# A change to a kernel

A Trainium2 kernel in Tile for eight cores. Each change is traced through the code before it is run; then its result is given, and at the end why.

## The inputs

From the reference program:

~~~python
kernel_name = 'mk_prb_d2_jaxref_r8_5742ad'
~~~

The reference program's inputs, by name, type and shape, before any split over the cores:

~~~text
L0_attn_X: bfloat16 [2, 1024, 512]
L0_attn_Wq: bfloat16 [512, 512]
L0_attn_Wk: bfloat16 [512, 128]
L0_attn_Wv: bfloat16 [512, 128]
L0_attn_Wo: bfloat16 [512, 512]
L0_ffn_W: bfloat16 [512, 512]
L0_ffn_bias: bfloat16 [512]
L0_ffn_A: bfloat16 [16, 16, 512]
L0_ffn_Bf: bfloat16 [16, 512, 16]
L0_ffn_coeffs: bfloat16 [16]
L0_ffn_scales: bfloat16 [16]
L1_attn_bv_q: bfloat16 [4, 128]
L1_attn_bv_k: bfloat16 [4, 128]
L1_attn_bv_v: bfloat16 [4, 128]
L1_ffn_router_w: bfloat16 [512, 16]
L1_ffn_router_b: bfloat16 [16]
L1_ffn_router_bias: bfloat16 [16]
L1_ffn_ew1: bfloat16 [16, 512, 128]
L1_ffn_eb1: bfloat16 [16, 128]
L1_ffn_ew2: bfloat16 [16, 512, 128]
L1_ffn_eb2: bfloat16 [16, 128]
L1_ffn_ew3: bfloat16 [16, 128, 512]
L1_ffn_eb3: bfloat16 [16, 512]
L1_ffn_sw1: bfloat16 [512, 256]
L1_ffn_sb1: bfloat16 [256]
L1_ffn_sw2: bfloat16 [512, 256]
L1_ffn_sb2: bfloat16 [256]
L1_ffn_sw3: bfloat16 [256, 512]
L1_ffn_sb3: bfloat16 [512]
~~~

## The kernel

This version passes the check below. Parts that the changes do not touch are left out, as marked.

~~~python
from contextlib import ExitStack
import ml_dtypes
import numpy as np
import concourse.bass as bass
from concourse import mybir
F32 = mybir.dt.float32
BF16 = mybir.dt.bfloat16
I32 = mybir.dt.int32
ALU = mybir.AluOpType
ACTF = mybir.ActivationFunctionType
AX = mybir.AxisListType
GROUPS = [list(range(8))]
NEG = -1.0e30
SHIFT = 300.0
def input_shard_spec():
    eight = ("core_a", "core_b", "hbm")
    return {"L0_ffn_W": (eight, None), "L0_ffn_Bf": (None, eight, None)}
def _tables():
    j = np.arange(64)
    inv = 1.0 / 10000.0 ** (np.arange(8, dtype=np.float32) / 8)
    rope = np.zeros((8, 2, 128, 32), np.float32)
    small = np.zeros((8, 2, 128, 16), np.float32)
    diag = np.zeros((8, 128, 32), np.float32)
    p = np.arange(128)
    for r in range(8):
        for g in range(2):
# ... lines 27 to 33 left out
            key = np.tile(np.arange(8), 2)
# ... lines 35 to 52 left out
    return (
        np.ascontiguousarray(rope.transpose(0, 2, 1, 3)).reshape(8, 128, 64),
        masks.astype(bf),
        ident.astype(bf),
        er,
        bones.reshape(128, 256).astype(bf),
        iota,
    )
def kernel(tc, ins, outs):
    nc = tc.nc
    out = outs[0]
    pe, dve, act, pool, sp = nc.tensor, nc.vector, nc.scalar, nc.gpsimd, nc.sync
    tabs = [nc.inline_tensor(a, name=f"tab{i}") for i, a in enumerate(_tables())]
    rope_t, mask_t, ident_t, er_t, bones_t, iota_t = tabs
    ET = mybir.EngineType
    with ExitStack() as ctx:
        cst = ctx.enter_context(tc.tile_pool(name="cst", bufs=1))
        wk = ctx.enter_context(tc.tile_pool(name="wk", bufs=2))
        pp = ctx.enter_context(tc.tile_pool(name="pp", bufs=5))
        psS = ctx.enter_context(tc.tile_pool(name="psS", bufs=2, space=bass.MemoryType.PSUM))
        psM = ctx.enter_context(tc.tile_pool(name="psM", bufs=2, space=bass.MemoryType.PSUM))
        psO = ctx.enter_context(tc.tile_pool(name="psO", bufs=1, space=bass.MemoryType.PSUM))
        psY = ctx.enter_context(tc.tile_pool(name="psY", bufs=1, space=bass.MemoryType.PSUM))
        ctx.enter_context(tc.manual_schedule(engines={ET.PE, ET.DVE, ET.Activation, ET.SP, ET.Pool}))
        pid = nc.sync.partition_id()
        def sb(shape, dt, name, tag=None, bufs=1):
            return cst.tile(shape, dt, name=name, tag=tag or name, bufs=bufs)
        early = tc.tile_pool(name="early", bufs=1)
        ea = early.__enter__()
        late = []
        def eb(shape, dt, name, tag=None, bufs=1):
            return ea.tile(shape, dt, name=name, tag=tag or name, bufs=bufs)
        def lb(shape, dt, name, tag=None, bufs=1):
            if not late:
                early.__exit__(None, None, None)
                late.append(ctx.enter_context(tc.tile_pool(name="late", bufs=1, reuse_waits="tile")))
            return late[0].tile(shape, dt, name=name, tag=tag or name, bufs=bufs)
        def mtile(shape, dt):
            return psM.tile(shape, dt, name="m", tag="m")
        heavy = []
        def load(out_ap, in_ap, depth=None):
            ins_ = sp.dma_start(out=out_ap, in_=in_ap)
            if depth:
                if len(heavy) >= depth:
                    tc.add_manual_dep(
                        ins_.ins, heavy[-depth].ins.name,
                        mybir.DependencyInfo(mybir.DependencyClass.Sync, mybir.DependencyReason.DATA), reason="queue depth")
                heavy.append(ins_)
            return ins_
        xq = [eb([128, 512], BF16, f"xq{g}") for g in range(2)]
        xr = ins["L0_attn_X"][:, :, :].rearrange("b (i r) d -> r b i d", r=8)
        ident = sb([128, 128], BF16, "ident")
        wkv = eb([128, 2, 4, 128], BF16, "wkv")
        rope = eb([128, 64], F32, "rope")
        wq = eb([128, 4, 512], BF16, "wq")
        maskb = sb([128, 64], BF16, "maskb")
        idhalf = sb([128, 128], BF16, "idhalf")
        def load_x(g):
            for b in range(2):
                sp.dma_start(
                    out=xq[g][64 * b : 64 * b + 64, :], in_=xr[bass.ds(pid, 1), b, 64 * g : 64 * g + 64, :].rearrange("o i d -> (o i) d"))
        act.dma_start(out=ident[:], in_=ident_t[:, :])
        load_x(0)
        act.dma_start(out=wkv[:, 0], in_=ins["L0_attn_Wk"][:, :].rearrange("(p k) n -> p k n", k=4))
        act.dma_start(out=wkv[:, 1], in_=ins["L0_attn_Wv"][:, :].rearrange("(p k) n -> p k n", k=4))
        load_x(1)
        sp.dma_start(out=wq[:], in_=ins["L0_attn_Wq"][:, :].rearrange("(p k) n -> p k n", k=4))
        sp.dma_start(out=rope[:], in_=rope_t[bass.ds(pid, 1), :, :].rearrange("o p f -> (o p) f"))
        sp.dma_start(out=maskb[:], in_=mask_t[bass.ds(pid, 1), :, :].rearrange("o p f -> (o p) f"))
        qs = [eb([128, 2, 4, 4, 32], BF16, f"qs{g}") for g in range(2)]
        ks = [eb([128, 8, 32], BF16, f"ks{g}") for g in range(2)]
        vp = [sb([128, 2, 4, 8, 32], BF16, f"vp{g}") for g in range(2)]
        nhalf = sb([128, 1], F32, "nhalf")
        btile = sb([1, 18, 2, 128], BF16, "btile")
        ones1 = sb([1, 128], BF16, "ones1")
        b3 = sb([32, 512], BF16, "b3")
        ones = sb([128, 1], BF16, "ones")
        gm = [sb([128, 8], F32, f"gm{g}") for g in range(2)]
        gt = [sb([128, 32], BF16, f"gt{g}") for g in range(2)]
        pool.memset(nhalf[:], -0.5)
        half = sb([128, 1], BF16, "half")
        pool.memset(half[:], 0.5)
        def clear_kq(g):
            dve.memset(ks[g][:], 0.0)
            dve.memset(ks[g][:, :, 16:17], 1.0)
            dve.memset(qs[g][:], 0.0)
        def clear_v(g, eng):
            eng.memset(vp[g][:], 0.0)
            eng.memset(vp[g][:, :, :, :, 16:17], 1.0)
        clear_kq(0)
        kz = eb([128, 2, 4, 16], BF16, "kz")
        wz = sb([128, 512], BF16, "wz")
        dve.memset(wz[:], 0.0)
        def warm(n):
            wp = psS.tile([128, 2, 512], F32, name="S", tag="S")
            for i in range(n):
                pe.matmul(wp[:, i % 2, :], wz[:, 0:128], wz[:], start=True, stop=True, skip_group_check=True)
        def dm(n, place="Y"):
            wp = (psY if place == "Y" else psO).tile([128, 512], F32, name="dm", tag=place)
            for i in range(n):
                pe.matmul(wp[:], wz[:, 0:128], wz[:], start=True, stop=True, skip_group_check=True)
        warm(14)
        dve.memset(kz[:], 0.0)
        clear_v(0, dve)
        clear_kq(1)
        pool.memset(ones[:], 1.0)
        for g in range(2):
            pool.memset(gm[g][:], -3.0e38)
            pool.memset(gt[g][:], 0.0)
            pool.memset(gt[g][:, 16:17], 1.0)
        pool.memset(ones1[:], 1.0)
        pool.memset(b3[:], 0.0)
        pool.tensor_tensor(out=idhalf[:], in0=ident[:], in1=half[:].to_broadcast([128, 128]), op=ALU.mult)
        xn = [eb([128, 512], BF16, f"xn{g}") for g in range(2)]
        xnT = [eb([128, 4, 128], BF16, f"xnT{g}") for g in range(2)]
        vown = [eb([128, 128], BF16, f"vown{g}") for g in range(2)]
        kown = [eb([128, 2, 128], BF16, f"kown{g}") for g in range(2)]
        kg = [eb([128, 8, 2, 128], BF16, f"kg{g}") for g in range(2)]
        vg = [eb([128, 8, 128], BF16, f"vg{g}") for g in range(2)]
        kr = [sb([128, 2, 2, 4, 8, 16], BF16, f"kr{g}") for g in range(2)]
        qT0 = [eb([128, 2, 4, 128], BF16, f"qT0{g}") for g in range(2)]
        qT = [sb([128, 2, 4, 128], BF16, f"qT{g}") for g in range(2)]
        cmax = [eb([128, 8, 4], F32, f"cmax{g}") for g in range(2)]
        xF = [sb([128, 512], F32, f"xF{g}") for g in range(2)]
        x1 = [sb([128, 512], F32, f"x1{g}") for g in range(2)]
        def ln_bn(x_ap, name):
            st = wk.tile([128, 6], F32, name=name + "_st")
            dve.bn_stats(out=st[:], in_=x_ap)
            return st
        def ln_rs(st, name):
            mv = wk.tile([128, 2], F32, name=name + "_mv")
            dve.bn_aggr(out=mv[:], in_=st[:])
            ve = wk.tile([128, 1], F32, name=name + "_ve")
            dve.tensor_scalar(out=ve[:], in0=mv[:, 1:2], scalar1=1e-5, scalar2=None, op0=ALU.add)
            rs = wk.tile([128, 1], F32, name=name + "_rs")
            pool.tensor_tensor(out=rs[:], in0=ve[:], in1=nhalf[:], op=ALU.pow)
            return mv, rs
        def ln_stats(x_ap, name):
            return ln_rs(ln_bn(x_ap, name), name)
        def ln_apply(x_ap, out_ap, mv, rs):
            dve.tensor_scalar(out=out_ap, in0=x_ap, scalar1=mv[:, 0:1], scalar2=rs[:], op0=ALU.subtract, op1=ALU.mult)
        def xn_transpose(g):
            tp = mtile([128, 4, 128], BF16)
            xv = xn[g][:].rearrange("p (c k) -> p k c", k=4)
            for c in range(4):
                pe.transpose(tp[:, c, :], xv[:, c, :], ident[:])
            act.copy(out=xnT[g][:], in_=tp[:])
        def do_rope(src, n, g, outs4, name, hold=None):
            cosA = rope[:, 32 * g : 32 * g + 16]
            sinA = rope[:, 32 * g + 16 : 32 * g + 32]
            t1 = ea.tile([128, n, 16], F32, name=name + "_t1", tag="rt1", bufs=2)
            t2 = ea.tile([128, n, 16], F32, name=name + "_t2", tag="rt2", bufs=2)
            s3 = src.rearrange("p (h d) -> p h d", d=16)
            dve.tensor_tensor(out=t1[:], in0=s3, in1=cosA.unsqueeze(1).to_broadcast([128, n, 16]), op=ALU.mult)
            dve.tensor_tensor(out=t2[:, :, 0:8], in0=s3[:, :, 8:16], in1=sinA[:, 0:8].unsqueeze(1).to_broadcast([128, n, 8]), op=ALU.mult)
            dve.tensor_tensor(out=t2[:, :, 8:16], in0=s3[:, :, 0:8], in1=sinA[:, 8:16].unsqueeze(1).to_broadcast([128, n, 8]), op=ALU.mult)
            if hold is not None:
                hold.append(lambda: outs4(t1, t2))
                return
            outs4(t1, t2)
        def kv_proj(g):
            kv = mtile([128, 2, 128], F32)
            for n in range(2):
                for c in range(4):
                    pe.matmul(kv[:, n, :], xnT[g][:, c, :], wkv[:, n, c, :], start=(c == 0), stop=(c == 3))
            return kv
        def k_rope(g, kv):
            def fin(t1, t2):
                dve.tensor_tensor(out=ks[g][:, :, 0:16], in0=t1[:], in1=t2[:], op=ALU.add)
            do_rope(kv[:, 0, :], 8, g, fin, "rk")
            act.copy(out=vown[g][:], in_=kv[:, 1, :])
        def k_transpose(g):
            tp = mtile([128, 2, 128], BF16)
            for h in range(2):
                pe.transpose(tp[:, h, :], ks[g][:, 4 * h : 4 * h + 4, :].rearrange("p k d -> p (k d)"), ident[:])
            act.copy(out=kown[g][:], in_=tp[:])
        def kv_gather(g):
            with tc.collective(replica_groups=GROUPS, shared_outs=[kg[g][:], vg[g][:]], sems=2) as cc:
                i1 = cc.remote_dma_broadcast_einops(
                    kg[g][:].rearrange("p r h i -> p r (h i)"), kown[g][:].rearrange("p h i -> p (h i)"),
                    remote_sem=cc.sems[0], repeat="R p f -> S p R f")
                i2 = cc.remote_dma_broadcast_einops(
                    vg[g][:], vown[g][:], remote_sem=cc.sems[1], repeat="R (k r) f -> S (R r) k f", sizes={"r": 16})
                cc.wait_inc(cc.sems[0], i1, acquire=[kg[g][:]])
                cc.wait_inc(cc.sems[1], i2, acquire=[vg[g][:]])
        def k_unpack(g, b, hs=(0, 1)):
            for h in hs:
                dve.tensor_copy(
                    out=kr[g][:, b, h].rearrange("p k r i -> p r k i"),
                    in_=kg[g][:, :, h, 64 * b : 64 * b + 64].rearrange("p r (k i) -> p r k i", k=4))
        def v_unpack(g):
            dve.tensor_copy(
                out=vp[g][:, :, :, :, 0:16].rearrange("p b k h d -> p (b k) h d"),
                in_=vg[g][:].rearrange("p k (h d) -> p k h d", d=16))
        def q_transpose(g, dst, h, eng):
            tp = mtile([128, 4, 128], BF16)
            for gg in range(4):
                pe.transpose(tp[:, gg, :], qs[g][:, h, gg, :, :].rearrange("p s d -> p (s d)"), ident[:])
            if eng is act:
                act.copy(out=dst[:, h], in_=tp[:])
            else:
                dve.tensor_copy(out=dst[:, h], in_=tp[:])
        def q_proj(g):
            qp = (psO, psY)[g].tile([128, 512], F32, name="qp", tag="OY"[g])
            for c in range(4):
                pe.matmul(qp[:], xnT[g][:, c, :], wq[:, c, :], start=(c == 0), stop=(c == 3))
            return qp
        def q_rope(g, qp, hold=None):
            def fin(t1, t2):
                for h in range(2):
                    o4 = qs[g][:, h, :, :, 0:16].rearrange("p g s d -> p s g d")
                    a4 = t1[:, 16 * h : 16 * h + 16, :].rearrange("p (s g) d -> p s g d", s=4)
                    b4 = t2[:, 16 * h : 16 * h + 16, :].rearrange("p (s g) d -> p s g d", s=4)
                    dve.tensor_tensor(out=o4, in0=a4, in1=b4, op=ALU.add)
            do_rope(qp[:], 32, g, fin, "rq", hold)
        def first_keys():
            for s in range(4):
                rows = slice(32 * s, 32 * s + 32)
                dve.tensor_copy(
                    out=kz[rows, :, s, :].rearrange("p h (b r) -> p h b r", b=2),
                    in_=kg[0][rows, :, :, :].rearrange("p r h (b i) -> p h b r i", b=2)[:, :, :, :, 0])
        def shift_scores(g):
            S = mtile([128, 8, 64], F32)
            pe.matmul(
                S[:].rearrange("p a (s k) -> p (a s) k", s=4), ident[:],
                maskb[:, 16 * g : 16 * g + 16].unsqueeze(1).to_broadcast([128, 32, 16]),
                start=True, stop=False, skip_group_check=True)
            for hg in range(8):
                pe.matmul(
                    S[:, hg, :], qT0[g][:, hg // 4, hg % 4, :], kz[:, hg // 4].rearrange("p s k -> p (s k)"),
                    start=False, stop=True, skip_group_check=True)
            return S
        def shift_write(g, h, S):
            hs = slice(4 * h, 4 * h + 4)
            dve.tensor_reduce(
                out=cmax[g][:, hs], in_=S[:, hs].rearrange("p a (s k) -> p a s k", s=4), axis=AX.X, op=ALU.max)
            dve.tensor_scalar(
                out=qs[g][:, h, :, :, 16], in0=cmax[g][:, hs], scalar1=SHIFT, scalar2=-1.0, op0=ALU.add, op1=ALU.mult)
        ws = eb([64, 512], BF16, "ws")
        load(ws[:], ins["L0_ffn_W"][:, :])
        bfs = eb([64, 16, 16], BF16, "bfs")
        load(bfs[:], ins["L0_ffn_Bf"][:, :, :].rearrange("e o r -> o e r"))
        amat = eb([128, 2, 512], BF16, "amat")
        load(amat[:], ins["L0_ffn_A"][:, :, :].rearrange("(c e) r d -> (e r) c d", c=2))
        er = eb([16, 256], F32, "er")
        load(er[:], er_t[:, :])
        cw = eb([16, 2], BF16, "cw")
        load(cw[:, 0:1], ins["L0_ffn_coeffs"][:].unsqueeze(1))
        load(cw[:, 1:2], ins["L0_ffn_scales"][:].unsqueeze(1))
        biasB = eb([128, 512], BF16, "biasB")
        load(biasB[:], ins["L0_ffn_bias"][:].partition_broadcast(128))
        wfo = eb([128, 4, 64], BF16, "wfo")
        wfg = eb([128, 8, 4, 64], BF16, "wfg")
        wer = eb([128, 2], F32, "wer")
        bft = eb([128, 2, 64], BF16, "bft")
        def ffn_a():
            wps = mtile([128, 2], F32)
            for c in range(2):
                pe.matmul(wps[:, c : c + 1], er[:, c * 128 : (c + 1) * 128], cwf[:], start=True, stop=True)
            dve.tensor_copy(out=wer[:], in_=wps[:])
        def ffn_b():
            tpb = mtile([128, 2, 64], BF16)
            for c in range(2):
                pe.transpose(tpb[:, c, :], bfs[:, 8 * c : 8 * c + 8, :].rearrange("o e r -> o (e r)"), ident[0:64, 0:64])
            for c in range(2):
                dve.tensor_scalar(out=bft[:, c, :], in0=tpb[:, c, :], scalar1=wer[:, c : c + 1], scalar2=None, op0=ALU.mult)
# ... lines 319 to 330 left out
                return
            dve.tensor_copy(out=wfo[:], in_=wf[:])
            with tc.collective(replica_groups=GROUPS, shared_outs=[wfg[:]], sems=1) as cc:
                i1 = cc.remote_dma_broadcast_einops(
                    wfg[:].rearrange("p r d o -> p r (d o)"), wfo[:].rearrange("p d o -> p (d o)"),
                    remote_sem=cc.sems[0], repeat="R p f -> S p R f")
                cc.wait_inc(cc.sems[0], i1, acquire=[wfg[:]])
        def ffn_x(g, half):
            fp = mtile([128, 256], F32)
            cs = slice(256 * half, 256 * half + 256)
            for c in range(4):
                pe.matmul(fp[:].rearrange("p (r o) -> p r o", r=4), xnT[g][:, c, :], wfg[:, 4 * half : 4 * half + 4, c, :], start=(c == 0), stop=(c == 3))
            dve.tensor_tensor(out=xF[g][:, cs], in0=fp[:], in1=xF[g][:, cs], op=ALU.add)
        bn0 = ln_bn(xq[0][:], "ln0")
        mv0, rs0 = ln_rs(bn0, "ln0")
        bn1 = ln_bn(xq[1][:], "ln0")
        ln_apply(xq[0][:], xn[0][:], mv0, rs0)
        mv1, rs1 = ln_rs(bn1, "ln0")
        xn_transpose(0)
        ln_apply(xq[1][:], xn[1][:], mv1, rs1)
        kv0 = kv_proj(0)
        k_rope(0, kv0)
        xn_transpose(1)
        qp0 = q_proj(0)
        k_transpose(0)
        kv_gather(0)
        q_rope(0, qp0)
        kv1 = kv_proj(1)
        k_rope(1, kv1)
        qp1 = q_proj(1)
        warm(2)
        q_transpose(0, qT0[0], 0, act)
        q_transpose(0, qT0[0], 1, act)
        k_transpose(1)
        warm(3)
        first_keys()
        k_unpack(0, 0, (0,))
        S0 = shift_scores(0)
        kv_gather(1)
        later = []
        q_rope(1, qp1, later)
        warm(2)
        shift_write(0, 0, S0)
        q_transpose(0, qT[0], 0, act)
        shift_write(0, 1, S0)
        q_transpose(0, qT[0], 1, act)
        later[0]()
        k_unpack(0, 0, (1,))
        v_unpack(0)
        k_unpack(0, 1)
        clear_v(1, pool)
        cwf = eb([16, 1], F32, "cwf")
        pool.tensor_tensor(out=cwf[:], in0=cw[:, 0:1], in1=cw[:, 1:2], op=ALU.mult)
        for g in range(2):
            pool.tensor_tensor(out=xF[g][:], in0=xq[g][:], in1=biasB[:], op=ALU.add)
        gate_u = eb([1, 16], BF16, "gate_u")
        sp.dma_start(out=gate_u[:], in_=kg[1][0:1, 7, 0, 0:16])
        D = 4
        wo = sb([128, 4, 512], BF16, "wo")
        load(wo[:], ins["L0_attn_Wo"][:, :].rearrange("(k p) n -> p k n", p=128), D)
        bvB = eb([128, 512], BF16, "bvB")
        load(bvB[:], ins["L1_attn_bv_v"][:, :].rearrange("h d -> (h d)").partition_broadcast(128), D)
        bvT = eb([128, 3, 4], BF16, "bvT")
        for n, nm in enumerate(("q", "k", "v")):
            load(bvT[:, n, :], ins["L1_attn_bv_" + nm][:, :].rearrange("h d -> d h"), D)
        rw = sb([128, 4, 16], BF16, "rw")
        load(rw[:], ins["L1_ffn_router_w"][:, :].rearrange("(p k) n -> p k n", k=4), D)
        rbB = sb([128, 2, 16], BF16, "rbB")
        load(rbB[:, 0, :], ins["L1_ffn_router_b"][:].partition_broadcast(128), D)
        load(rbB[:, 1, :], ins["L1_ffn_router_bias"][:].partition_broadcast(128), D)
        iota = sb([1, 16], F32, "iota")
        load(iota[:], iota_t[:, :], D)
        for n, (ebn, sbn) in enumerate((("L1_ffn_eb1", "L1_ffn_sb1"), ("L1_ffn_eb2", "L1_ffn_sb2"))):
            load(btile[:, 0:16, n, :], ins[ebn][:, :].unsqueeze(0), D)
            load(btile[:, 16:18, n, :], ins[sbn][:].rearrange("(o t i) -> o t i", o=1, t=2), D)
        load(b3[0:16, :], ins["L1_ffn_eb3"][:, :], D)
        load(b3[16:17, :], ins["L1_ffn_sb3"][:].unsqueeze(0), D)
        sw12 = sb([128, 2, 4, 256], BF16, "sw12")
        for n, nm in enumerate(("sw1", "sw2")):
            load(sw12[:, n], ins["L1_ffn_" + nm][:, :].rearrange("(p k) i -> p k i", k=4), D)
        sw3 = sb([128, 2, 512], BF16, "sw3")
        load(sw3[:], ins["L1_ffn_sw3"][:, :].rearrange("(e i) o -> i e o", e=2), D)
        w12 = sb([128, 16, 2, 4, 128], BF16, "w12")
        w3 = sb([128, 16, 512], BF16, "w3")
        for ep in range(8):
            e2 = slice(2 * ep, 2 * ep + 2)
            for n, nm in enumerate(("ew1", "ew2")):
                load(w12[:, e2, n], ins["L1_ffn_" + nm][e2, :, :].rearrange("e (p k) i -> p e k i", k=4), D)
            load(w3[:, e2, :], ins["L1_ffn_ew3"][e2, :, :].rearrange("e i o -> i e o"), D)
        al = eb([128, 3, 4], F32, "al")
        vbB = sb([128, 4, 128], BF16, "vbB")
        qk = sb([128, 4], F32, "qk")
        ab = eb([128, 12], BF16, "ab")
        onesq = eb([128, 128], BF16, "onesq")
        pool.memset(onesq[:], 1.0)
        def bind_0():
            dve.scalar_tensor_tensor(
                out=ab[:], in0=bvT[:].rearrange("p n h -> p (n h)"), scalar=-1.0, in1=bvT[:].rearrange("p n h -> p (n h)"), op0=ALU.mult, op1=ALU.max)
        def bind_a():
            ap_ = mtile([128, 12], F32)
            pe.matmul(ap_[:], onesq[:], ab[:], start=True, stop=True)
            dve.tensor_copy(out=al[:].rearrange("p n h -> p (n h)"), in_=ap_[:])
            sg = eb([128, 2, 4], F32, "sg")
            dve.tensor_scalar(out=sg[:], in0=bvT[:, 0:2, :], scalar1=0.0, scalar2=2.0, op0=ALU.is_ge, op1=ALU.mult)
            dve.tensor_scalar(out=sg[:], in0=sg[:], scalar1=-1.0, scalar2=None, op0=ALU.add)
            qk2 = eb([128, 4], F32, "qk2")
            cst_scale = float(128.0**-0.5 * 4.0 * 0.5 / (128.0 * 128.0))
            dve.tensor_tensor(out=qk[:], in0=sg[:, 0, :], in1=sg[:, 1, :], op=ALU.mult)
            dve.tensor_tensor(out=qk2[:], in0=al[:, 0, :], in1=al[:, 1, :], op=ALU.mult)
            dve.scalar_tensor_tensor(out=qk[:], in0=qk[:], scalar=cst_scale, in1=qk2[:], op0=ALU.mult, op1=ALU.mult)
        def bind_b():
            sgv = eb([128, 512], F32, "sgv")
            dve.tensor_scalar(out=sgv[:], in0=bvB[:], scalar1=0.0, scalar2=2.0, op0=ALU.is_ge, op1=ALU.mult)
            alv = eb([128, 4], F32, "alv")
            dve.tensor_scalar(out=alv[:], in0=al[:, 2, :], scalar1=0.5 / 128.0, scalar2=None, op0=ALU.mult)
            dve.scalar_tensor_tensor(
                out=vbB[:], in0=sgv[:].rearrange("p (h d) -> p h d", h=4), scalar=-1.0,
                in1=alv[:].unsqueeze(2).to_broadcast([128, 4, 128]), op0=ALU.add, op1=ALU.mult)
        mD = maskb[:, 32:48]
        m01 = maskb[:, 48:64]
        Ot = {}
        Pt = {}
        Pl = {}
        oT = {}
        def q0w(G, k):
            q0 = 16 * (k - 4 * G) if k >= 4 * G else 0
            return q0, 64 - q0
        def offsets(u):
            offs = [0]
            for b, h, k in u["items"]:
                offs.append(offs[-1] + 4 * q0w(u["G"], k)[1])
            return offs
        def unit_s(u):
            G, sp2 = u["G"], u["sp2"]
            offs = offsets(u)
            S = psS.tile([128, 2, 512], F32, name="S", tag="S")
            for n, (b, h, k) in enumerate(u["items"]):
                q0, w = q0w(G, k)
                for s2 in range(2):
                    s = 2 * sp2 + s2
                    pe.matmul(
                        S[:, s2, offs[n] : offs[n + 1]].rearrange("p (g w) -> p g w", g=4),
                        kr[k // 4][32 * s : 32 * s + 32, b, h, k % 4, :, :].rearrange("p r i -> p (r i)"),
                        qT[G][32 * s : 32 * s + 32, h, :, 64 * b + q0 : 64 * b + 64],
                        start=True, stop=True, skip_group_check=True)
            tag = "P4" if u["shared"] else "P"
            P = pp.tile([128, 2, 512], BF16, name=tag, tag=tag, bufs=2 if u["shared"] else 5)
            Pl[id(u)] = act.activation(out=P[:], in_=S[:], func=ACTF.Exp, scale=0.25)
            Pt[id(u)] = P
            n = 0
            while n < len(u["items"]):
                b, h, k = u["items"][n]
                m = n + 1
                if k >= 4 * G:
# ... lines 485 to 487 left out
                    v = P[:, :, offs[n] : offs[m]].rearrange("p s (g w) -> p s g w", w=w)[:, :, :, 0:16]
                    Pl[id(u)] = dve.tensor_tensor(out=v, in0=v, in1=mD.unsqueeze(1).unsqueeze(1).to_broadcast([128, 2, 4 * (m - n), 16]), op=ALU.min)
                n = m
        def pair_pv(pair, bsel, last=False):
            G = pair[0]["G"]
            offs = offsets(pair[0])
            O = Ot[(G, bsel)]
            first = True
            for n, (b, h, k) in enumerate(pair[0]["items"]):
# ... lines 497 to 499 left out
                for u in pair:
                    P = Pt[id(u)]
                    for s2 in range(2):
# ... lines 503 to 507 left out
                        if first:
                            tc.add_manual_dep(
                                m.ins, Pl[id(pair[-1])].ins.name,
                                mybir.DependencyInfo(mybir.DependencyClass.Sync, mybir.DependencyReason.DATA), reason="four column tiles together")
                            first = False
        def o_copy(G, b):
            if G not in oT:
                oT[G] = sb([128, 2, 4, 2, 64], BF16, f"oT{G}")
            dve.tensor_copy(out=oT[G][:, :, :, b, :], in_=Ot[(G, b)][:])
        def norm_steps(G):
            hold = {}
            def a():
                tp = mtile([128, 2, 4, 128], BF16)
                for h in range(2):
                    for g in range(4):
                        pe.transpose(tp[:, h, g, :], oT[G][:, h, g].rearrange("p b i -> p (b i)"), ident[:])
                t5 = tp[:].rearrange("p h g (s d) -> p (h g) s d", s=4)
                rd = wk.tile([128, 8, 4], F32, name="rd")
                dve.reciprocal(out=rd[:], in_=t5[:, :, :, 16])
                On = wk.tile([128, 512], BF16, name="On", bufs=1)
                for h in range(2):
                    dve.tensor_tensor(
                        out=On[:, 256 * h : 256 * h + 256].rearrange("p (s g d) -> p g s d", s=4, g=4), in0=t5[:, 4 * h : 4 * h + 4, :, 0:16],
                        in1=rd[:, 4 * h : 4 * h + 4].unsqueeze(3).to_broadcast([128, 4, 4, 16]), op=ALU.mult)
                hold["On"] = On
            def t():
                onT = wk.tile([128, 4, 128], BF16, name="onT", bufs=1)
                tq = mtile([128, 4, 128], BF16)
                for c in range(4):
                    pe.transpose(tq[:, c, :], hold["On"][:, c * 128 : (c + 1) * 128], ident[:])
                dve.tensor_copy(out=onT[:], in_=tq[:])
                hold["t"] = onT
            def p(half):
                cs = slice(256 * half, 256 * half + 256)
                px = mtile([128, 256], F32)
                for c in range(4):
                    pe.matmul(px[:], hold["t"][:, c, :], wo[:, c, cs], start=(c == 0), stop=(c == 3))
                if half == 0:
                    hold["st"] = wk.tile([128, 2, 6], F32, name="ln1_st")
                dve.tensor_tensor(out=x1[G][:, cs], in0=px[:], in1=xF[G][:, cs], op=ALU.add)
                dve.bn_stats(out=hold["st"][:, half, :], in_=x1[G][:, cs])
            return dict(a=a, t=t, p0=lambda: p(0), p1=lambda: p(1), hold=hold)
        k1r, v1g, p1h = {}, {}, []
        def layer1_steps(G):
            hd = {}
            if G == 0:
                p1h.append(lb([128, 8, 2, 4, 64], BF16, "p1"))
            p1 = p1h[0]
            def ln():
                hd["st"] = ln_rs(L[G]["hold"]["st"], "ln1")
            def ap():
                xn1 = wk.tile([128, 512], BF16, name="xn1")
                ln_apply(x1[G][:], xn1[:], *hd["st"])
                hd["xn1"] = xn1
            def trp():
                x1P = lb([128, 4, 128], BF16, f"x1P_{G}")
                tp = mtile([128, 4, 128], BF16)
                xv = hd["xn1"][:].rearrange("p (c k) -> p k c", k=4)
                for c in range(4):
                    pe.transpose(tp[:, c, :], xv[:, c, :], ident[:])
                dve.tensor_copy(out=x1P[:], in_=tp[:])
                hd["x1P"] = x1P
            def tr():
                xn1 = hd["xn1"]
                x1T = lb([128, 4, 128], BF16, f"x1T_{G}")
                tp = mtile([128, 4, 128], BF16)
                for c in range(4):
                    pe.transpose(tp[:, c, :], xn1[:, c * 128 : (c + 1) * 128], ident[:])
                act.copy(out=x1T[:], in_=tp[:])
                v1 = lb([128, 512], BF16, f"v1_{G}")
                dve.tensor_tensor(out=v1[:], in0=xn1[:], in1=vbB[:].rearrange("p h d -> p (h d)"), op=ALU.mult)
# ... lines 579 to 592 left out
            def q1_scale():
                q1T = lb([128, 4, 128], BF16, f"q1T_{G}")
                hd["q1T"] = q1T
                for h in range(4):
                    dve.tensor_scalar(out=q1T[:, h, :], in0=hd["x1T"][:, h, :], scalar1=qk[:, h : h + 1], scalar2=None, op0=ALU.mult)
            def unpack(h, eng):
                if h == 0:
                    k1r[G] = lb([128, 4, 2, 4, 8, 16], BF16, f"k1r_{G}")
                k1g = hd["k1g"]
                for b in range(2):
                    o = k1r[G][:, h, b].rearrange("p k r i -> p r k i")
                    i = k1g[:, :, h, 64 * b : 64 * b + 64].rearrange("p r (k i) -> p r k i", k=4)
                    if eng is act:
                        act.copy(out=o, in_=i)
                    else:
                        eng.tensor_copy(out=o, in_=i)
            def router_a():
                lg = mtile([128, 16], F32)
                for c in range(4):
                    pe.matmul(lg[:], hd["x1P"][:, c, :], rw[:, c, :], start=(c == 0), stop=False)
                pe.matmul(lg[:], ident[:], rbB[:, 0, :], start=False, stop=True)
                mx = wk.tile([128, 1], F32, name="mx")
                dve.tensor_reduce(out=mx[:], in_=lg[:], axis=AX.X, op=ALU.max, negate=True)
                ex = wk.tile([128, 16], F32, name="ex")
                sm = wk.tile([128, 1], F32, name="sm")
                act.activation(out=ex[:], in_=lg[:], func=ACTF.Exp, bias=mx[:], accum_out=sm[:])
                hd["ex"], hd["sm"] = ex, sm
            def router_b():
                rs = wk.tile([128, 1], F32, name="rsm")
                dve.reciprocal(out=rs[:], in_=hd["sm"][:])
                sc = wk.tile([128, 16], F32, name="sc")
                dve.scalar_tensor_tensor(out=sc[:], in0=hd["ex"][:], scalar=rs[:], in1=rbB[:, 1, :], op0=ALU.mult, op1=ALU.add)
                dve.tensor_reduce(out=gm[G][:, 0:4], in_=sc[:].rearrange("p (g e) -> p g e", g=4), axis=AX.X, op=ALU.max)
                g8 = wk.tile([128, 8], F32, name="g8")
                dve.max(out=g8[:], in_=gm[G][:])
                pen = wk.tile([128, 4], F32, name="pen")
                dve.tensor_scalar(out=pen[:], in0=gm[G][:, 0:4], scalar1=g8[:, 1:2], scalar2=NEG, op0=ALU.is_lt, op1=ALU.mult)
                mk = wk.tile([128, 16], F32, name="mk")
                dve.tensor_tensor(
                    out=mk[:].rearrange("p (g e) -> p g e", g=4), in0=sc[:].rearrange("p (g e) -> p g e", g=4),
                    in1=pen[:].unsqueeze(2).to_broadcast([128, 4, 4]), op=ALU.add)
                e8 = wk.tile([128, 8], F32, name="e8")
                dve.max(out=e8[:], in_=mk[:])
                sel = wk.tile([128, 16], BF16, name="sel")
# ... lines 637 to 639 left out
            def slots_a():
                cp = mtile([1, 16], F32)
                pe.matmul(cp[:], ones[:], hd["sel"][:], start=True, stop=True)
                key = wk.tile([1, 16], F32, name="key")
                dve.scalar_tensor_tensor(out=key[:], in0=cp[:], scalar=0.5, in1=iota[:], op0=ALU.is_gt, op1=ALU.mult)
                v8 = wk.tile([1, 8], F32, name="v8")
                dve.max(out=v8[:], in_=key[:])
                ix = sb([1, 8], mybir.dt.uint32, f"ix{G}")
                dve.max_index(out=ix[:], in_max=v8[:], in_values=key[:])
                hd["ix"], hd["key"] = ix, key
                hd["e"] = {}
            def slots_b():
                key = hd["key"]
                kn = sb([1, 16], F32, f"kn{G}")
                dve.tensor_scalar(out=kn[:], in0=key[:], scalar1=-1.0, scalar2=None, op0=ALU.mult)
                v8b = sb([1, 8], F32, f"v8b{G}")
                dve.max(out=v8b[:], in_=kn[:])
                more = sb([1, 1], I32, f"more{G}")
                dve.tensor_scalar(out=more[:], in0=v8b[:, 7:8], scalar1=-0.5, scalar2=None, op0=ALU.is_lt)
                hd["kn"], hd["v8b"], hd["more"] = kn, v8b, more
            def load_slots(base):
                ix = hd["ix"] if base == 0 else hd["ix2"]
                _, vals = nc.values_load_multi_w_load_instructions(
                    ix[0:1, :], engines=[ET.PE], min_val=0, max_val=15,
                    skip_runtime_bounds_check_because="position found by max_index in a row of 16")
                hd["e"][base] = list(vals)
            def gates(base):
                es = hd["e"][base]
                gp = mtile([128, 8], F32)
                for j in range(8):
                    pe.matmul(gp[:, j : j + 1], idhalf[:], gt[G][:, bass.ds(es[j], 1)], start=(j == 0), stop=True, skip_group_check=True)
                gs = wk.tile([128, 8], F32, name="gs", tag=f"gs{base}", bufs=1)
                dve.tensor_copy(out=gs[:], in_=gp[:])
                hd[("gs", base)] = gs
            def yinit():
                tg = mtile([32, 128], BF16)
                pe.transpose(tg[:], gt[G][:], ident[:])
                gT = wk.tile([32, 128], BF16, name="gT")
                dve.tensor_copy(out=gT[:], in_=tg[:])
                hd["gT"] = gT
            def yinit2():
                pe.matmul(hd["Y"][:], hd["gT"][:], b3[:], start=False, stop=False, skip_group_check=True)
            def moe_p(base, ep, e):
                if e == 0:
                    if G == 1 and base == 0:
                        p = psS.tile([128, 2, 512], F32, name="S", tag="S")[:, 0, :].rearrange("p (n e i) -> p n e i", e=2, n=2)
# ... lines 686 to 688 left out
                    for j in range(2):
                        if base is None:
                            pe.matmul(p[:, j], ones1[:], btile[:, 16:18, j, :], start=(j == 0), stop=False, skip_group_check=True)
                        else:
                            bt = btile[:, bass.ds(hd["e"][base][2 * ep + j], 1), :, :].rearrange("p o n i -> p (o n) i")
                            pe.matmul(p[:, :, j, :], ones1[:], bt, start=(j == 0), stop=False, skip_group_check=True)
                p = hd[("p", base, ep)]
                if base is None:
# ... lines 697 to 699 left out
                else:
                    for c in range(4):
                        rt = w12[:, bass.ds(hd["e"][base][2 * ep + e], 1), :, c, :].rearrange("p o n i -> p (o n) i")
                        pe.matmul(p[:, :, e, :], hd["x1P"][:, c, :], rt, start=False, stop=(c == 3), skip_group_check=True)
            def moe_t(base, ep):
                th = wk.tile([128, 2, 128], BF16, name="th", tag=f"moth{base or 0}", bufs=1 if base == 8 else 2)
                act.activation(out=th[:], in_=hd[("p", base, ep)][:, 0], func=ACTF.Tanh, scale=0.5)
                hd[("th", base, ep)] = th
            def moe_v(base, ep):
                p, th = hd[("p", base, ep)], hd[("th", base, ep)]
                u = wk.tile([128, 2, 128], BF16, name="u", tag=f"mou{base or 0}", bufs=1 if base == 8 else 2)
                dve.scalar_tensor_tensor(out=u[:], in0=th[:], scalar=1.0, in1=p[:, 0], op0=ALU.add, op1=ALU.mult)
                v = wk.tile([128, 2, 128], BF16, name="v", tag=f"mov{base or 0}", bufs=1 if base == 8 else 3)
# ... lines 713 to 720 left out
            def moe_h(base, ep, eng):
                tp = mtile([128, 2, 128], BF16)
                for e in range(2):
                    pe.transpose(tp[:, e, :], hd[("v", base, ep)][:, e, :], ident[:])
                hT = wk.tile([128, 2, 128], BF16, name="hT", tag=f"mohT{base or 0}", bufs=1 if base == 8 else 3)
                if eng is act:
                    act.copy(out=hT[:], in_=tp[:])
                else:
                    dve.tensor_copy(out=hT[:], in_=tp[:])
                hd[("h", base, ep)] = hT
            def moe_a(base, ep):
                moe_p(base, ep, 0)
                moe_p(base, ep, 1)
                moe_t(base, ep)
                moe_v(base, ep)
                moe_h(base, ep, dve)
            def moe_b(base, ep):
                hT = hd[("h", base, ep)]
                if base is None:
                    hd["Y"] = (psY, psO)[G].tile([128, 512], F32, name="Y", tag="YO"[G])
                for e in range(2):
                    rt = sw3[:, e, :] if base is None else w3[:, bass.ds(hd["e"][base][2 * ep + e], 1), :].rearrange("p o i -> p (o i)")
                    pe.matmul(hd["Y"][:], hT[:, e, :], rt, start=(base is None and e == 0), stop=False, skip_group_check=True)
            def more_slots():
                rv = nc.values_load(
# ... lines 746 to 769 left out
            def at_s(u):
                S = psS.tile([128, 2, 512], F32, name="S", tag="S")
# ... lines 772 to 777 left out
                T = pp.tile([128, 2, 512], BF16, name="P", tag="P")
# ... lines 779 to 786 left out
            def at_d(u):
                T = hd[("T", id(u))]
                n = 0
                while n < len(u):
                    b, k, bank, off = u[n]
                    q0, w = q0w(G, k)
                    if w == 64 and k < 4 * G:
# ... lines 794 to 796 left out
                        if (m - n) % 2 == 0 and b == 0:
                            dve.tensor_scalar(
                                out=p1[:, k : k + (m - n) // 2].rearrange("p k b h q -> p (k b h q)"),
                                in0=T[:].rearrange("p a q -> p (a q)")[:, 512 * bank + off : 512 * bank + off + 256 * (m - n)],
                                scalar1=1.0, scalar2=None, op0=ALU.add)
# ... lines 802 to 806 left out
                    src = T[:, bank, off : off + 4 * w * (m - n)].rearrange("p (h w) -> p h w", w=w)
                    dst = p1[:, k, b : b + m - n].rearrange("p b h q -> p (b h) q")
                    if k < 4 * G:
                        dve.tensor_scalar(out=dst, in0=src, scalar1=1.0, scalar2=None, op0=ALU.add)
                    else:
                        dve.scalar_tensor_tensor(
                            out=dst[:, :, q0 : q0 + 16], in0=src[:, :, 0:16], scalar=1.0,
                            in1=m01.unsqueeze(1).to_broadcast([128, 4 * (m - n), 16]), op0=ALU.add, op1=ALU.mult)
                        if w > 16:
                            dve.tensor_scalar(out=dst[:, :, q0 + 16 : 64], in0=src[:, :, 16:w], scalar1=1.0, scalar2=None, op0=ALU.add)
                    n = m
            def fin_h(half):
                cs = slice(256 * half, 256 * half + 256)
                yo = lb([128, 256], BF16, f"yoh_{half}")
                dve.tensor_tensor(out=yo[:], in0=hd["Y"][:, cs], in1=x1[G][:, cs], op=ALU.add)
                hd[("yo", half)] = yo
# ... lines 823 to 835 left out
            def at_pv(u, heads=range(4)):
                for h in heads:
                    for b, k, bank, off in u:
                        pe.matmul(
                            hd["Y"][64 * b : 64 * b + 64, h * 128 : (h + 1) * 128], p1[:, k, b, h, :],
                            v1g[k // 4][:, 4 * b + k % 4, h * 128 : (h + 1) * 128], start=False, stop=False, skip_group_check=True)
            def zero_p1():
                for kk in range(1, 4):
                    pool.memset(p1[:, kk + 4 * G, :, :, 0 : 16 * kk], 0.0)
            def fin_y():
                yo = lb([128, 512], BF16, f"yo_{G}")
                hd["yo"] = yo
                dve.tensor_tensor(out=yo[:], in0=hd["Y"][:], in1=x1[G][:], op=ALU.add)
            def fin_g():
                yo = hd["yo"]
                fg = lb([128, 8, 512], BF16, f"fg_{G}", "fg", 1)
                with tc.collective(replica_groups=GROUPS, shared_outs=[fg[:]], sems=1) as cc:
                    i1 = cc.remote_dma_broadcast_einops(fg[:], yo[:], remote_sem=cc.sems[0], repeat="R p f -> S p R f")
                    cc.wait_inc(cc.sems[0], i1, acquire=[fg[:]])
                for b in range(2):
                    sp.dma_start(
                        out=out[b, 512 * G : 512 * G + 512, :].rearrange("(i r) d -> i r d", r=8),
                        in_=fg[64 * b : 64 * b + 64, :, :])
            d = dict(ln=ln, ap=ap, tp=trp, tr=tr, rt=router_a, rb=router_b, zp=zero_p1, sl=slots_a, sn=slots_b, yi=yinit, y2=yinit2,
                     ld=lambda: load_slots(0), g=lambda: gates(0), sb=lambda: moe_b(None, 0),
                     q1=q1_scale, more=more_slots, fy=fin_y, fg=fin_g)
            for h in range(4):
                for nm, eng in (("A", act), ("D", dve), ("P", pool)):
                    d[f"k{h}{nm}"] = lambda h=h, eng=eng: unpack(h, eng)
            for nm, base, eps in (("s", None, (0,)), ("m", 0, range(4))):
                for ep in eps:
                    key = "S" if base is None else f"m{ep}"
                    d[key + "x"] = lambda base=base, ep=ep: moe_p(base, ep, 0)
                    d[key + "y"] = lambda base=base, ep=ep: (moe_p(base, ep, 1), moe_t(base, ep))
                    d[key + "v"] = lambda base=base, ep=ep: moe_v(base, ep)
                    d[key + "h"] = lambda base=base, ep=ep: moe_h(base, ep, (dve, act)[G])
                    if base is not None:
                        d[key + "b"] = lambda ep=ep: moe_b(0, ep)
            for i, u in enumerate(units1):
                d[f"s{i}"] = lambda u=u: at_s(u)
                d[f"d{i}"] = lambda u=u: at_d(u)
                d[f"v{i}"] = lambda u=u: at_pv(u)
                d[f"v{i}l"] = lambda u=u: at_pv(u, (0, 1))
                d[f"v{i}r"] = lambda u=u: at_pv(u, (2, 3))
            d["f0"] = lambda: fin_h(0)
            d["f1"] = lambda: fin_h(1)
            d["fa"] = fin_all
            d["n"] = len(units1)
            return d
        def unit(G, sp2, items, shared=False):
            return dict(G=G, sp2=sp2, items=items, shared=shared)
        plan = []
        for G in range(2):
            packs = [(0, 1, 3)] if G == 0 else [(0, 1), (2, 3), (4, 5, 7)]
            us = {b: [[unit(G, sp2, [(b, h, k) for k in pk]) for sp2 in range(2)] for h in range(2) for pk in packs] for b in range(2)}
            sh = [unit(G, sp2, [(b, h, 2 if G == 0 else 6) for b in range(2) for h in range(2)], True) for sp2 in range(2)]
            seq = [(pr, 0, None) for pr in us[0]] + [(sh, 0, "o0")] + [(pr, 1, None) for pr in us[1]]
            seq[-1] = (seq[-1][0], 1, sh)
            plan += seq
        L = {}
        def steps(G, names):
            for nm in names.split():
                if nm == "p0" and G == 0:
                    L[0].update(layer1_steps(0))
                    dve.tensor_scalar(out=sw3[:], in0=sw3[:], scalar1=0.5, scalar2=None, op0=ALU.mult)
                L[G][nm]()
        def open_layer(G):
            L[G] = dict(norm_steps(G), **layer1_steps(G))
        sh1 = []
        sh1 = []
        sh1 = []
        lo = [
            lambda: (dm(1, "O"), q_transpose(1, qT0[1], 0, dve), ffn_a()),
            lambda: (q_transpose(1, qT0[1], 1, dve), dm(1)),
            lambda: sh1.append(shift_scores(1)),
            lambda: (shift_write(1, 0, sh1[0]), shift_write(1, 1, sh1[0]), dm(2)),
            lambda: (ffn_b(), dm(2)),
            lambda: (q_transpose(1, qT[1], 0, act), dm(1)),
            lambda: (q_transpose(1, qT[1], 1, dve), ffn_c(0)),
            lambda: (ffn_c(1), k_unpack(1, 0), dm(1)),
            lambda: (dm(2), k_unpack(1, 1)),
            lambda: (dm(1), v_unpack(1), bind_0()),
        ]
        hi = ["bind dm1", "a", "X00", "t dm1", "X01", "p0", "p1 ln", "X10", "X11 ap dm1", "dm2", "tp dm1", "tr dm1", "rt zp dm1", "Sx", "Sy", "rb dm2", "Sv dm2", "sl Sh dm1", "sn yi ld dm1", "g sb m0x",
              "m0y y2", "m0v m1x", "m1y m0h q1", "m1v m0b m2x", "m2y m1h k0P k1P k2P k3P", "m1b"]
        def slot(n):
            if n < len(lo):
                if lo[n]:
                    lo[n]()
                return
            n -= len(lo)
            if n == 0:
                ab_now()
            if n < len(hi):
                steps(0, hi[n])
        def ab_now():
            L[0] = dict(norm_steps(0))
            for g in range(2):
                for half in range(2):
                    L[0][f"X{g}{half}"] = lambda g=g, half=half: ffn_x(g, half)
            L[0]["bind0"] = bind_0
            L[0]["bind"] = lambda: (bind_a(), bind_b())
            L[0]["dm1"] = lambda: dm(1)
            L[0]["dm2"] = lambda: dm(2)
        def pv_of(entry):
            pair, b, extra = entry
            G = pair[0]["G"]
            if (G, b) not in Ot:
                Ot[(G, b)] = psO.tile([128, 2, 4, 64], F32, name="O", tag="O")
            pair_pv(pair, b, last=extra is not None)
            if extra == "o0":
                o_copy(G, 0)
            elif extra is not None:
                pair_pv(extra, 1, last=True)
                o_copy(G, 1)
        k = 0
        for n in range(len(plan) + 1):
            if n == 1:
                dm(4, "O")
            if n < len(plan):
                unit_s(plan[n][0][0])
            if n:
                slot(k)
                k += 1
            if n < len(plan):
                unit_s(plan[n][0][1])
            if n:
                pv_of(plan[n - 1])
                slot(k)
                k += 1
        open_layer(1)
        while k < len(lo) + len(hi):
            slot(k)
            k += 1
        steps(0, "m2v")
        steps(1, "a")
        steps(0, "m3x m3y m2h")
        steps(1, "t")
        steps(0, "m2b s0 m3v")
        steps(1, "p0 p1")
        steps(0, "s1 m3h")
        steps(1, "ln")
        steps(0, "m3b d0")
        steps(1, "ap")
        steps(0, "d1 v0 v1")
        steps(1, "tp tr rt zp Sx Sy rb Sv")
        steps(0, "more")
        dm(2, "O")
        steps(1, "sl Sh")
        steps(0, "fy")
        steps(1, "k0P k1P k2P k3P")
        steps(0, "fg")
        steps(1, "sb yi sn q1")
        dm(2)
        steps(1, "ld g m0x m0y more m0v m1x m1y m0h m1v m2x m2y m0b m1h s0 m2v y2 m1b d0 m3x m3y m2h s1 m3v s2 m2b m3h d1 v0 s3 m3b d2 v1 d3 v2l v3l f0 v2r v3r f1 fa")
~~~

## The check

Each version is built for the chip and then run in the instruction-level simulator with its race detector on. The run must end, and the outputs must be finite and agree with the reference within bounds. A version can fail by a data race, a semaphore race, a deadlock, NaN or inf, wrong values, a read of memory that it has not written, or a refusal by the build. The simulator fills memory that was never written with NaN and refuses most reads of bytes that still belong to an earlier tile. Tile gives a tile its slot at its first write; tiles of one tag take their slots in the order in which the code first writes them, while other ready work may be reordered; a deadlock over slots is found when the kernel is built. The race detector takes semaphore waits and drains, with what follows from them, as order. Queue order serves between TensorE's matmuls and transposes, except in the row-tile case below; on another engine it does not order a compute instruction's write after an earlier compute instruction's read, whatever the distance. It also counts as data races, when nothing orders them, two engines on one PSUM bank and 32-partition quadrant, reads included; two matmuls from different row tiles of one tiling mode into one bank and quadrant; and two Pool instructions in which different Q7 cores both read or both write the same 16 partitions, the cores being counted from each operand's start partition. A wait on an engine's compute instruction covers its earlier compute instructions. Most reads of SBUF or PSUM bytes last written under another tensor's name are refused, padding included.

## Change 1, to the kernel above

~~~diff
--- before.py
+++ after.py
@@ -123,8 +123,8 @@
         ks = [eb([128, 8, 32], BF16, f"ks{g}") for g in range(2)]
         vp = [sb([128, 2, 4, 8, 32], BF16, f"vp{g}") for g in range(2)]
         nhalf = sb([128, 1], F32, "nhalf")
-        btile = sb([1, 18, 2, 128], BF16, "btile")
-        ones1 = sb([1, 128], BF16, "ones1")
+        btile = sb([128, 18, 2, 128], BF16, "btile")
+        ones1 = sb([128, 128], BF16, "ones1")
         b3 = sb([32, 512], BF16, "b3")
         ones = sb([128, 1], BF16, "ones")
         gm = [sb([128, 8], F32, f"gm{g}") for g in range(2)]
@@ -161,6 +161,7 @@
             pool.memset(gt[g][:], 0.0)
             pool.memset(gt[g][:, 16:17], 1.0)
         pool.memset(ones1[:], 1.0)
+        pool.memset(btile[:], 0.0)
         pool.memset(b3[:], 0.0)
         pool.tensor_tensor(out=idhalf[:], in0=ident[:], in1=half[:].to_broadcast([128, 128]), op=ALU.mult)
         xn = [eb([128, 512], BF16, f"xn{g}") for g in range(2)]
@@ -401,8 +402,8 @@
         iota = sb([1, 16], F32, "iota")
         load(iota[:], iota_t[:, :], D)
         for n, (ebn, sbn) in enumerate((("L1_ffn_eb1", "L1_ffn_sb1"), ("L1_ffn_eb2", "L1_ffn_sb2"))):
-            load(btile[:, 0:16, n, :], ins[ebn][:, :].unsqueeze(0), D)
-            load(btile[:, 16:18, n, :], ins[sbn][:].rearrange("(o t i) -> o t i", o=1, t=2), D)
+            load(btile[0:1, 0:16, n, :], ins[ebn][:, :].unsqueeze(0), D)
+            load(btile[0:1, 16:18, n, :], ins[sbn][:].rearrange("(o t i) -> o t i", o=1, t=2), D)
         load(b3[0:16, :], ins["L1_ffn_eb3"][:, :], D)
         load(b3[16:17, :], ins["L1_ffn_sb3"][:].unsqueeze(0), D)
         sw12 = sb([128, 2, 4, 256], BF16, "sw12")
@@ -916,7 +917,7 @@
             lambda: (dm(2), k_unpack(1, 1)),
             lambda: (dm(1), v_unpack(1), bind_0()),
         ]
-        hi = ["bind dm1", "a", "X00", "t dm1", "X01", "p0", "p1 ln", "X10", "X11 ap dm1", "dm2", "tp dm1", "tr dm1", "rt zp dm1", "Sx", "Sy", "rb dm2", "Sv dm2", "sl Sh dm1", "sn yi ld dm1", "g sb m0x",
+        hi = ["bind dm1", "a", "X00", "t dm1", "X01", "p0", "p1 ln", "X10", "X11 ap dm1", "dm2", "tp dm1", "tr dm1", "rt zp dm1", "Sx", "Sy", "rb dm2", "Sv dm2", "sl Sh dm2", "sn yi ld dm2", "g sb m0x",
               "m0y y2", "m0v m1x", "m1y m0h q1", "m1v m0b m2x", "m2y m1h k0P k1P k2P k3P", "m1b"]
         def slot(n):
             if n < len(lo):
@@ -974,14 +975,20 @@
         steps(0, "m2b s0 m3v")
         steps(1, "p0 p1")
         steps(0, "s1 m3h")
+        dm(2, "O")
         steps(1, "ln")
         steps(0, "m3b d0")
+        dm(3, "O")
         steps(1, "ap")
         steps(0, "d1 v0 v1")
-        steps(1, "tp tr rt zp Sx Sy rb Sv")
+        dm(1, "O")
+        steps(1, "tp")
+        dm(1, "O")
+        steps(1, "tr rt zp Sx Sy rb Sv")
         steps(0, "more")
+        dm(4, "O")
+        steps(1, "sl Sh")
         dm(2, "O")
-        steps(1, "sl Sh")
         steps(0, "fy")
         steps(1, "k0P k1P k2P k3P")
         steps(0, "fg")
~~~

### Trace

1. The diff, hunk by hunk.
 - `btile` goes from [1,18,2,128] to [128,18,2,128] BF16 and `ones1` from [1,128] to [128,128], both in pool `cst`, each with its own tag.
 - A new `pool.memset(btile[:], 0.0)` is added between the memsets of `ones1` and `b3`.
 - The four `btile` loads write `btile[0:1, ...]` instead of `btile[:, ...]`.
 - In `hi`, `sl Sh dm1` becomes `sl Sh dm2` and `sn yi ld dm1` becomes `sn yi ld dm2`: two more matmuls into `psY`, tag "Y".
 - In the tail, new `dm(2,"O")`, `dm(3,"O")`, `dm(1,"O")`, `dm(1,"O")` and `dm(4,"O")` appear; the old `dm(2,"O")` now follows `sl Sh`; the `tp tr ...` string is split. They touch `psO`, tag "O".

2. Space. `btile` takes 18*2*128*2 = 9216 bytes per partition before and after, since a tile of one partition reserves its free bytes on all partitions. `ones1` takes 256 bytes both ways. Growth is zero.

3. The matmul operands. The shared-expert bias reads `pe.matmul(p[:, j], ones1[:], btile[:, 16:18, j, :], start=(j == 0), ...)`: stationary [128,128], moving [128,2,128], so K=128, M=128, N=256. The routed one reads `btile[:, bass.ds(hd["e"][base][2*ep+j], 1), :, :].rearrange("p o n i -> p (o n) i")`, which is [128,2,128], N=256 into `p[:, :, j, :]`. Both operands start at partition 0 and have equal K. N stays at or below 512, and each output remains the slice it was, so the operands are legal.

4. Does the sum stay the bias? Out[m,n] = sum over partitions of 1.0 * btile[p,n]. Row 0 holds the bias and rows 1 to 127 hold 0.0, so the result is row 0 exactly, in fp32 accumulation. This needs every row of both tiles written. `pool.memset(ones1[:], 1.0)` covers 128 rows through `[:]`, and `pool.memset(btile[:], 0.0)` covers 128 rows and all 18 slots. Nothing unwritten is read.

5. Does the zeroing land after a load and wipe row 0? The memset is issued in the setup section. The loads come later in the code, after `D = 4`. `load(btile[0:1, 0:16, n, :], ...)` overwrites bytes of the same tile, so Tile records a write after a write between Pool and the DMA and gives the load a wait. `b3` already has the same form: `pool.memset(b3[:], 0.0)`, then `load(b3[0:16, :], ..., D)`. The manual edge in `load` only adds a second wait. Row 0 ends with the bias: slots 0 to 15 from `L1_ffn_eb1/2`, 16 and 17 from the `sb` vectors, for n = 0 and 1. The 16 plus 2 slots cover all 18.

6. Shapes of the loads. `btile[0:1, 0:16, n, :]` is [1,16,128] and the source `unsqueeze(0)` is [1,16,128]; `btile[0:1, 16:18, n, :]` is [1,2,128] and the source is [1,2,128]. These agree with the previous shapes.

7. Could SP waiting on Pool make a cycle? Before the new memset, Pool has the memsets of `nhalf`, `half`, `ones`, `gm`, `gt` and `ones1`, and none of these awaits an SP load. The first later Pool instruction that does wait for data is `idhalf`, on `ident`, which the ACT queue loads. The memset therefore completes unconditionally and the SP wait ends.

8. Q7 cores: the Trainium skill's GPSIMD page warns that Pool queue order is no barrier between cores. The memset starts at partition 0, so core k writes partitions 16k to 16k+15. Its neighbours, `ones1` over 128 partitions and `b3` over 32, also start at 0 and are other tensors. No two cores meet on the same 16 partitions of one tensor.

9. The `hi` change. `dm2` is registered in `ab_now` as `dm(2)` and stays in `L[0]` after `L[0].update(layer1_steps(0))`, whose printed keys contain no `dm2`; `rb dm2` and `Sv dm2` already use it there. Is tag "Y" live at that point? `Y` for G=0 is created by `moe_b(None, 0)`, which is step `sb` in the next slot, `g sb m0x`. The dm tiles at `sl Sh dm2` and `sn yi ld dm2` are first written before that. `yi` ends in a copy to SBUF and uses `psM`; `y2` touches Y only afterwards. When `sb` takes the single slot, its first matmul has `start=True` and e=0 over all 128 partitions and 512 columns, so it clears the written bits and overwrites the dm residue. The value of Y is unaffected.

10. The "O" dm calls. `psO` has one slot. Users in code order: `qp0`, early dm, `Ot[(0,0)]`, `Ot[(0,1)]`, `Ot[(1,0)]`, `Ot[(1,1)]`, tail dms, then Y for G=1. The last Ot is read by `o_copy(1,1)` in the plan loop, ahead of the tail. First new call: `dm(2,"O")` after `m3h`; its matmul waits for that DVE copy, whose result `steps(1,"a")` has already consumed in `pe.transpose(... oT[G] ...)`. No cycle arises, because the copy needs nothing issued after the dm.

11. Middle trips: `dm(3,"O")`, then one, one, four and two. Each takes the slot from a dm tile that only PE wrote and nobody reads, so there is no cross-engine access and PE order serves; all have K=128, one row tile. Last trip: `steps(1,"sb ...")` allocates Y for G=1 after every "O" dm. Its `start=True` matmul overwrites 128x512. The following `dm(2)` is in `psY`, after `fy` has read Y of G=0, and is unchanged.

12. Could `more` hold "O" open? Part of `more_slots` and `moe_p` is left out. The printed accumulator for G=0 is `psY`, and `dm(2,"O")` already ran between `more` and Y of G=1. The new calls before `more` lie outside its block and end before it in PE order.

13. PSUM banks: `psS` 2x2, `psM` 2, `psO` 1 and `psY` 1 make 8. A dm tile is 512*4 = 2048 bytes, one bank of its own, so no other engine shares it during the dm. `wz` lies in `cst`, is written once by DVE, and is only read afterwards.

14. Moved steps. `tp` then `tr rt zp Sx Sy rb Sv` keeps its order, as does `more`, `sl Sh`, `fy`. `hd["x1P"]` is set in `tp` before `rt` uses it. No wait is removed. `Sh` for G=1 uses `mtile`, unaffected by the dms around it.

15. Weighing: the riskiest new access is the K=128 read of `btile`, whose rows 1 to 127 must be zero; `pool.memset(btile[:], 0.0)`, ordered ahead of the row-0 loads by Tile, closes it. The next riskiest is the "O" dm against `Ot[(1,1)]`, closed by `o_copy` preceding it. An unseen use of `ones1` or `btile` as a one-row operand in the left-out lines is the remaining doubt. The forecast is that the version will pass.

Verdict before the run: it passes the check (chance of passing: 92 in 100).

### Result

The version passed the check.

## Why change 1 passed

A near version deadlocked:

~~~text
concourse.bass_interp.DeadlockException: Deadlock detected!
Tile dm_1299 (needed by I-1300, InstMatmult from kernel.py::153) is waiting for a slot of tag 'Y' of pool 'psY' (bufs=1); all of that tag's slots are held by Y_1275.
If the tiles on a line above must be live at the same time, raise bufs= for their tag or give some of them another tag.
Core 0, ins I-1302, InstMatmult from kernel.py::472 deadlocked waiting for instruction I-1300, InstMatmult from kernel.py::153 to start in instruction I-1302
Core 0, ins I-1303, InstMatmult from kernel.py::472 deadlocked waiting for instruction I-1302, InstMatmult from kernel.py::472 to start in instruction I-1303
[cut]
~~~

From that version to this one:

~~~diff
--- before.py
+++ after.py
@@ -919,5 +919,5 @@
         ]
         hi = ["bind dm1", "a", "X00", "t dm1", "X01", "p0", "p1 ln", "X10", "X11 ap dm1", "dm2", "tp dm1", "tr dm1", "rt zp dm1", "Sx", "Sy", "rb dm2", "Sv dm2", "sl Sh dm2", "sn yi ld dm2", "g sb m0x",
-              "m0y y2 dm1", "m0v m1x", "m1y m0h q1", "m1v m0b m2x", "m2y m1h k0P k1P k2P k3P", "m1b"]
+              "m0y y2", "m0v m1x", "m1y m0h q1", "m1v m0b m2x", "m2y m1h k0P k1P k2P k3P", "m1b"]
         def slot(n):
             if n < len(lo):
~~~

The place where this change could most easily have broken is the added dummy matmuls on one-slot PSUM tags. `dm` takes a new tile of tag "Y" or "O", and both `psY` and `psO` have `bufs=1`, so no dummy may be written while an accumulator in that slot still has accesses to come.

In the passing version the extra "Y" dummies sit in `"sl Sh dm2"` and `"sn yi ld dm2"`. Both come before `"g sb m0x"`, where `moe_b(None, 0)` creates `hd["Y"]`. The next entry is `"m0y y2"`, without a dummy. The new "O" dummies come after `o_copy(1, 1)`, the last read of the attention tiles, and before `steps(1, "sb yi sn q1")` creates the Y for G=1 in `psO`.

The near version has `"m0y y2 dm1"`. There Y already holds the slot, and `m0b` and later steps up to `fy`, all issued after the dummy, still use it. The message says exactly this: tile `dm_1299` waits for tag 'Y' of `psY`, held by `Y_1275`. The matmuls queued behind the blocked one wait for it to start, so the steps that would finish Y never come.

The widened bias operand is sound too: `pool.memset(btile[:], 0.0)` writes all 128 rows, and the loads then fill row 0.

On a chip. No chip run of this version is shown, and a pass in the simulator leaves that open.

The trace in hindsight. The forecast was right. Steps 9, 10 and 11 decided it: step 9 places the "Y" dummies before `sb`, and steps 10 and 11 place the "O" dummies after `o_copy` and before the Y for G=1.
The numbers of steps 2, 3 and 13 recount correctly.

Step 12 leaned on left-out parts of `more_slots` and `moe_p`; the pass settles that doubt and the one in step 15 about unseen uses of `ones1` and `btile`.

To carry over. When a dummy matmul is added on a one-slot PSUM tag, list the tiles of that tag in code order and check that the previous one's last access is issued before the dummy and the next accumulator's first write comes after it.
